# A change to a kernel

A Trainium2 kernel in raw Bass. Each change is traced through the code before it is run; then its result is given, and at the end why.

## The inputs

From the reference program:

~~~python
kernel_name = 'mk_recurrent_d1_jaxref_r8_8e566e'
~~~

The reference program's inputs, by name, type and shape:

~~~text
L0_attn_inputs: float32 [8, 512, 128]
L0_attn_W_qkv: float32 [128, 4096]
L0_attn_W_out: float32 [2048, 128]
L0_ffn_gate_w: float32 [128, 8]
L0_ffn_gate_b: float32 [8]
L0_ffn_w1: float32 [8, 128, 512]
L0_ffn_b1: float32 [8, 512]
L0_ffn_w2: float32 [8, 512, 128]
L0_ffn_b2: float32 [8, 128]
~~~

## The kernel

This version passes the check below. Parts that the changes do not touch are left out, as marked.

~~~python
from contextlib import ExitStack
import numpy as np
import concourse.bass as bass
from concourse import mybir
F32 = mybir.dt.float32
F16 = mybir.dt.float16
U32 = mybir.dt.uint32
BF16 = mybir.dt.bfloat16
ALU = mybir.AluOpType
ACT = mybir.ActivationFunctionType
AX_X = mybir.AxisListType.X
P = 128
NB, SEQ, D = 8, 512, 128
TOK = NB * SEQ
NT = TOK // P
QT = SEQ // P
E, FF = 8, 512
FC = FF // P
HQ, HKV, DH = 32, 16, 64
WS = 64.0
EPS = 1e-5
BIG = 1e30
GROUPS = [[(0, 0, 0)], [(0, 1, 0), (0, 3, 384)], [(0, 2, 0), (1, 2, 256)], [(1, 0, 0)],
          [(1, 1, 0), (1, 3, 384)]]
ROUNDS = [[(3, 0)], [(0, 0), (2, 128)], [(1, 0)]]
NR = len(ROUNDS)
NG = len(GROUPS)
SLOTS = 2
GB = SLOTS * NG
BODIES = NB * HKV // SLOTS
HALF = BODIES // 2
BLK = 256
BT = BLK // P
NBLK = (2 * TOK + E * (BLK - 1)) // BLK
LOAD, STEP, PARTS = 2, 4, 2
WORD = 8
NBLK += -NBLK % WORD
STEPS = NBLK // STEP
FILL_FROM = STEPS - 4
PAIRS = HKV // SLOTS
UNROLL = 2
G_USERS = [
# ... lines 43 to 51 left out
ORDER = [
    {
# ... lines 54 to 60 left out
        "ACT": [
            ("E0", 0, 5), ("E1", 0, 13), ("E2", 0, 17), ("Q1", 1, 22), ("A1", -1, 26), ("E3", 0, 30), ("E4", 0, 34),
            ("V0", 1, 38), ("K0", 2, 41), ("R0", 2, 45), ("E5", 0, 47), ("W0", 1, 51), ("E6", 0, 57), ("E7", 0, 61),
            ("Q0", 2, 70), ("A0", 0, 74), ("E8", 0, 77), ("E9", 0, 81), ("C0", 1, 89), ("C1", 1, 98),
        ],
        "DVE": [
            ("O0", -3, 0), ("B2", 1, 7), ("B3", 1, 12), ("N1", -1, 17), ("B4", 1, 23), ("B5", 1, 26), ("Q1", 1, 28),
            ("A1", -1, 33), ("B6", 1, 37), ("B7", 1, 42), ("V0", 1, 46), ("K0", 2, 50), ("B8", 1, 55),
            ("B9", 1, 60), ("N0", 0, 65), ("B10", 1, 72), ("B11", 1, 74), ("Q0", 2, 77), ("A0", 0, 81),
            ("B0", 2, 91), ("B1", 2, 95),
        ],
        "POOL": [
# ... lines 73 to 75 left out
        ],
        "SP": [
            ("W0", 1, 4), ("A0", -1, 13), ("Q0", 1, 33), ("K0", 2, 55), ("A1", -1, 64), ("Q1", 1, 78),
            ("K1", 2, 96),
        ],
    },
    {
        "PE": [
            ("S0", 0, 0), ("P9", -1, 3), ("S1", 0, 5), ("Q1", 1, 9), ("M2", 1, 13), ("S2", 0, 15), ("V0", 1, 18),
            ("S3", 0, 23), ("M3", 1, 26), ("S4", 0, 28), ("K0", 2, 32), ("S5", 0, 36), ("P0", 0, 39), ("P1", 0, 42),
            ("P2", 0, 44), ("P3", 0, 47), ("M4", 1, 49), ("S6", 0, 52), ("S7", 0, 55), ("P4", 0, 59), ("Q0", 2, 61),
            ("M5", 1, 66), ("S8", 0, 67), ("S9", 0, 70), ("O0", -2, 74), ("M0", 2, 83), ("C0", 1, 85),
            ("P5", 0, 87), ("P6", 0, 90), ("P7", 0, 92), ("P8", 0, 95), ("M1", 2, 97),
        ],
        "ACT": [
            ("E0", 0, 5), ("E1", 0, 10), ("Q1", 1, 15), ("E2", 0, 20), ("A1", -1, 25), ("E3", 0, 29), ("F0", 0, 33),
            ("V0", 1, 35), ("K0", 2, 38), ("T0", -3, 38), ("E4", 0, 42), ("F1", 0, 46), ("E5", 0, 48), ("E6", 0, 57), ("E7", 0, 61),
            ("Q0", 2, 67), ("A0", 0, 72), ("E8", 0, 75), ("E9", 0, 79), ("C0", 1, 89), ("C1", 1, 98),
        ],
        "DVE": [
            ("B2", 1, 1), ("B3", 1, 6), ("N1", -1, 11), ("B4", 1, 18), ("B5", 1, 20), ("Q1", 1, 23), ("A1", -1, 30),
            ("B6", 1, 35), ("B7", 1, 39), ("K0", 2, 43), ("V0", 1, 48), ("B8", 1, 54), ("B9", 1, 59), ("N0", 0, 64),
            ("B10", 1, 70), ("B11", 1, 73), ("Q0", 2, 75), ("A0", 0, 80), ("B0", 2, 87), ("B1", 2, 92),
            ("O0", -2, 96),
        ],
# ... lines 101 to 104 left out
        ],
        "SP": [
            ("A0", -1, 2), ("Q0", 1, 33), ("K0", 2, 51), ("A1", -1, 60), ("H0", -4, 60), ("Q1", 1, 76), ("K1", 2, 93),
        ],
    },
]
AHEAD = {"PE": ("K0", "Q0", "Q1", "V0"), "ACT": ("K0", "Q0", "Q1", "V0"), "DVE": ("K0", "Q0", "Q1", "V0"),
         "SP": ("K0", "K1", "Q0", "Q1"), "POOL": ()}
def alibi_slopes():
    base = 2.0 ** (-2.0 ** (-(np.log2(HQ) - 3)))
    return (base ** np.arange(1, HQ + 1, dtype=np.float32)).astype(np.float32)
def build(nc, x, w_qkv, w_out, gate_w, gate_b, w1, b1, w2, b2, out):
    slopes = [float(s) for s in alibi_slopes()]
    ctx = ExitStack()
    with ctx:
        def sb(name, shape, dt):
            return ctx.enter_context(nc.sbuf_tensor(name, shape, dt))
        def sem(name):
            return ctx.enter_context(nc.semaphore(name))
        X = sb("X", [P, NT, D], F32)
# ... lines 125 to 149 left out
        NSTG, CH = 3, 2048
# ... lines 151 to 178 left out
        HID = FC * BLK
# ... lines 180 to 183 left out
        ROUTE = 6 * NT * E + 2 * NBLK * E + E * TOK // BLK
# ... lines 185 to 193 left out
        POS = DH + 1
        MARKS = POS + 2
        SHIFT = ((0, 32), (64, 96))
        LATE = P - MARKS
        HIDE_K, HIDE_Q = 32768.0, -65504.0
        spread = [sb(f"spread{par}", [P, QT, P], F16) for par in range(UNROLL)]
        V_HI, V_LO = 2, 4 + SLOTS * DH
        VW = V_LO + SLOTS * DH
        OUT_COL, DEN_COL = (1, 0), (0, DH)
# ... lines 203 to 207 left out
        def piece(i):
            return flat[:, i * SEQ:(i + 1) * SEQ]
# ... lines 210 to 217 left out
        slot_x = nc.dram_tensor("slot_x", (NBLK * BLK, 2 * D), F16).ap()
        slot_y = nc.dram_tensor("slot_y", (NBLK * BLK, D), F32).ap()
        outs = ctx.enter_context(nc.psum_tensor("outs", [P, 1024], F32))
        ps = [ctx.enter_context(nc.psum_tensor(f"ps{i}", [P, 512], F32))[:, :] if i not in (4, 5)
# ... lines 222 to 231 left out
            fin fin_last outd""".split()
        s = {n: sem("s_" + n) for n in names}
        for step in ("scored", "exp", "lo", "valued"):
            for u in range(NG):
                s[f"{step}{u}"] = sem(f"s_{step}{u}")
        for sl in range(SLOTS):
            s[f"rough{sl}"] = sem(f"s_rough{sl}")
            for h in range(2):
                s[f"peak{sl}{h}"] = sem(f"s_peak{sl}{h}")
        block = ctx.enter_context(nc.Block())
        def upper(ap):
            return ap.bitcast(BF16).rearrange("p (c two) -> p c two", two=2)[:, :, 1]
        def need(eng, name, value):
            if not (isinstance(value, int) and value <= 0):
                eng.wait_ge(s[name], value)
        def group_done(eng, step, n, u):
            need(eng, f"{step}{u % NG}", n * SLOTS + u // NG + 1)
        def slot_scored(eng, n, sl):
            group_done(eng, "scored", n, sl * NG + NG - 1)
        bodies_of_half = [0, HALF]
        def one_window(engine_name, tasks, w, lo, hi, phase, late=(), part=None):
            table = ORDER[lo // HALF][engine_name]
            for name, off, at in table:
                n = w + off
                if name[0] not in tasks or name == "O0" and n in late or (isinstance(w, int) and not lo <= n < hi):
                    continue
                if isinstance(w, int) and n == lo and name in AHEAD[engine_name]:
                    continue
                if part is not None and FILL_AT.get(name, at) * part[1] // 100 != part[0]:
                    continue
                tasks[name[0]](n, (phase + off) % UNROLL, int(name[1:]))
                if "Y" in tasks and isinstance(n, int) and (name, n) in FIRST_ONES[engine_name]:
                    tasks["Y"](FIRST_ONES[engine_name].index((name, n)))
        FIRST_ONES = {"DVE": [("B1", 0), ("B5", 0), ("B9", 0), ("Q0", 1), ("B9", 1), ("B11", 1), ("B5", 2), ("B9", 2), ("B5", 3), ("B9", 3),
                              ("B5", 5), ("B9", 5), ("B5", 6), ("A1", HALF - 1)],
                      "PE": [("S2", 0)], "ACT": [("E3", 0)],
                      "POOL": [("L3", 0), ("L7", 0), ("L1", 1), ("L5", 1), ("L9", 1), ("L3", 2), ("L7", 2), ("L3", 3), ("L7", 3)]}
        CHOICES = 4
        FILL_AT = {"M0": 84, "B0": 85, "B1": 85, "M1": 95, "M2": 18, "B4": 18, "B5": 18, "M3": 35, "B6": 35, "B7": 35, "M4": 51,
                   "B8": 51, "B9": 51, "M5": 68, "B10": 68, "B11": 68}
        def go_ahead(engine_name, tasks, lo, hi):
            bodies_of_half[:] = lo, hi
            for name in AHEAD[engine_name]:
                tasks[name[0]](lo, lo % UNROLL, int(name[1:]))
        def enter_bodies(engine_name, tasks, lo, hi):
            bodies_of_half[:] = lo, hi
            for w in (lo - 2, lo - 1):
                one_window(engine_name, tasks, w, lo, hi, w)
        def run_bodies(eng, engine_name, tasks, lo, hi):
            start, end = lo + (max(TWICE) + UNROLL if lo == 0 else 2 * UNROLL), hi - (2 * UNROLL if lo == 0 else UNROLL)
            for w in range(lo, start):
                one_window(engine_name, tasks, w, lo, hi, w)
            with eng.Fori(start // UNROLL, end // UNROLL) as i_:
                for c in range(UNROLL):
                    one_window(engine_name, tasks, i_ * UNROLL + c, lo, hi, c)
            for w in range(end, hi):
                one_window(engine_name, tasks, w, lo, hi, w)
        def leave_bodies(engine_name, tasks, lo, hi, late=()):
            for w in (hi, hi + 1, hi + 2):
                one_window(engine_name, tasks, w, lo, hi, w, late)
        LATE_O = [w + next(off for name, off, _ in ORDER[0]["PE"] if name == "O0") for w in (HALF, HALF + 1, HALF + 2)]
        LATE_O = [n for n in LATE_O if n < HALF]
        def begin_half(engine_name, tasks, lo, hi, b):
            bodies_of_half[:] = lo, hi
            blocks = (STEPS - FILL_FROM) * STEP * PARTS
            apart = 2
            for i, name in enumerate(AHEAD[engine_name]):
                if apart * i == b:
                    tasks[name[0]](lo, lo % UNROLL, int(name[1:]))
            b -= apart * len(AHEAD["PE"])
            each = (blocks - apart * len(AHEAD["PE"])) // 2
            if b >= 0:
                one_window(engine_name, tasks, lo - 2 + b // each, lo, hi, lo + b // each, part=(b % each, each))
        def block_done(eng, step, j, c):
            need(eng, step, j * STEP + c + 1)
        def store_done(eng, j, c):
            need(eng, f"ystore{c % 2}", (j * (STEP // 2) + c // 2 + 1) * 16)
        def fill_part(j, c, g):
            return ((j - FILL_FROM) * STEP + c) * PARTS + g
        stage_of = [stage[:, i, :] for i in range(NSTG)]
        SPLITS = [
# ... lines 313 to 316 left out
        K_PART, V_PART, Q_PART = range(len(SPLITS))
        O_STEPS = 4
        ZERO = NBLK * BLK // P * 2 * D
        ZERO_ROW = NT * 2 * D
        ZERO_DMAS = -(-ZERO // ZERO_ROW)
        def wx_chunk(w, n):
            return w[:, bass.ds(n, 1), :, :].rearrange("p g a d -> p (g a d)")
        def split_hi(i):
            name, src, hi, _ = SPLITS[i]
            nc.scalar.wait_ge(s[name], 16)
            nc.scalar.activation(hi, src, ACT.Copy, scale=WS).then_inc(s["whi"], 1)
        def split_lo(i):
            _, src, hi, lo = SPLITS[i]
            nc.vector.wait_ge(s["whi"], i + 1)
            nc.vector.scalar_tensor_tensor(out=lo, in0=src, scalar=WS, in1=hi, op0=ALU.mult, op1=ALU.subtract)\
                .then_inc(s["wlo"], 1)
        L, t1, one1, L2, one2, cw = (lg[:, i, :, :] for i in range(6))
        rank_of, total_of = L, t1[:, 0, :]
        def over_e(a):
            return a.unsqueeze(2).to_broadcast([P, NT, E])
        ev = eidx[:, :].unsqueeze(1).to_broadcast([P, NT, E])
        RANK = E * FC
        M_ps, S_ps, O_ps, G_ps = ps[0:2], ps[2:4], ps[4:6], ps[6:8]
        def bank_of(name):
            users_of = G_USERS[bodies_of_half[0] // HALF]
            return next(G_ps[b] for b, users in enumerate(users_of) if name in [user for user, _ in users])
        def bank_free(n, name):
            users = next(users for users in G_USERS[bodies_of_half[0] // HALF] if name in [user for user, _ in users])
            i = [user for user, _ in users].index(name)
            for back in range(1, len(users) + 1):
                user, off = users[i - back]
                body = n + off - users[i][1] - (1 if back > i else 0)
                if isinstance(body, int) and not bodies_of_half[0] <= body < bodies_of_half[1]:
                    continue
                last_reader = {"Q0": "ql0", "Q1": "ql1", "K0": "kl", "V0": "vl", "O0": "acc", "C0": f"crow{SLOTS - 1}"}[user]
                need(nc.tensor, last_reader, body + 1)
                return
        LAST = NT - QT
        def finishes(n):
            return not isinstance(n, int) or n - HALF < LAST
        def pair_of(n, par):
            return n - HALF - par, (n - HALF) // UNROLL + 1
        def tiles_of(m, t, k=2):
            return m[:, bass.ds(t, k), :].rearrange("p t d -> p (t d)")
        FIRST_SENT, TWICE = 4, (6, 9, 12, 15, 18)
        SENDERS = range(FIRST_SENT, FIRST_SENT + NT - len(TWICE))
        def sent_with(n, par):
            if not isinstance(n, int):
                return [(n - FIRST_SENT + len(TWICE), par, (n - FIRST_SENT) // UNROLL)]
            if n not in SENDERS:
                return []
            t = n - FIRST_SENT + len([b for b in TWICE if b <= n])
            more = [(t - 1, UNROLL, TWICE.index(n))] if n in TWICE else []
            return more + [(t, n % UNROLL, (n - FIRST_SENT) // UNROLL)]
        def x_bank(q):
            return ps[4] if q == 0 else ps[q % 4]
        def round_of(j):
            sl, j = divmod(j, NR * 2)
            return sl, j // 2, j % 2
        def v_bank():
            return bank_of("V0")[:, :].rearrange("p (t c) -> p t c", t=QT)
        def kv_head(n, sl):
            return bass.ds(pair_index(n) * SLOTS + sl, 1)
        def pair_index(n):
            return n % PAIRS
        sums = outs[:, :].rearrange("p (h x) -> p h x", h=2)[:, :, 0:QT * (DH + 1)]\
            .rearrange("p h (t c) -> p h t c", c=DH + 1)
        def values_of(sl):
            return sums[:, :, :, OUT_COL[sl]:OUT_COL[sl] + DH]
        def by_head(m):
            return m.rearrange("p (t h d) -> p h t d", t=QT, h=2)
        def batch_index(n):
            return n // PAIRS
        COPIES = [(k_st[0][1], k_st[0][0]), (k_st[1][0], k_st[0][0]), (k_st[1][1], k_st[0][0]),
                  (q_st[1][0], q_st[0][0]), (q_st[1][1], q_st[0][1])]
        ROW_STEPS = 3 + 2 + 5 + 2 * 4
        ot = out.rearrange("b (t p) d -> p (b t) d", p=P)
        @block.sync
        def _(sp):
            xt = x.rearrange("b (t p) d -> p (b t) d", p=P)
            def inputs(c):
                sp.dma_start(X[:, 8 * c:8 * c + 8, :], xt[:, 8 * c:8 * c + 8, :]).then_inc(s[f"x{c}"], 16)
# ... lines 399 to 413 left out
            def stack_queries(n, _, sl):
                sp.wait_ge(s[f"ql{sl}"], n + 1)
                sp.nop(nofuse=True)
                slot_scored(sp, n - 1, sl)
                sp.nop(nofuse=True)
                for h in range(2):
                    hi, lo = (q_raw[sl][DH * h:DH * h + DH, part, :] for part in range(2))
                    sp.dma_start(q_st[sl][h][0:DH, :, :], hi.unsqueeze(1).to_broadcast([DH, 2, SEQ]))\
                      .then_inc(s[f"qst{sl}"], 16)
                    sp.dma_start(q_st[sl][h][DH:2 * DH, 0, :], lo).then_inc(s[f"qst{sl}"], 16)
            def stack_keys(n, par, sl):
                sp.wait_ge(s["kl"], n + 1)
                sp.nop(nofuse=True)
                slot_scored(sp, n - 2, sl)
                sp.nop(nofuse=True)
                raw = k_raw[DH * sl:DH * sl + DH, :, :]
                hi, to = raw[:, 0, :], k_st[par][sl]
                sp.dma_start(to[DH:2 * DH, 0, :], hi).then_inc(s[f"kst{sl}"], 16)
                sp.dma_start(to[0:DH, 0:2, :].rearrange("p a c -> p (a c)"),
                             raw.rearrange("p a c -> p (a c)")).then_inc(s[f"kst{sl}"], 16)
            def turn_out(n, par, sl):
                sp.wait_ge(s[f"al{sl}"], n + 1)
                sp.nop(nofuse=True)
                need(sp, "op", n - 1)
                sp.nop(nofuse=True)
                sp.dma_start_transpose(aT[par][sl].rearrange("p (t q) -> p t q", q=P), a16[sl]).then_inc(s[f"ta{sl}"], 16)
            w2_chunks = w2.rearrange("e (c p) d -> p (e c) d", p=P)
            def load_weights(n, _par, _):
                need(sp, "w_lo", n)
                sp.nop(nofuse=True)
                w1_chunk = w1[bass.ds(n // FC, 1), :, bass.ds(n % FC * P, P)].rearrange("a d f -> d (a f)")
                w2_chunk = w2_chunks[:, bass.ds(n, 1), :].rearrange("p a d -> p (a d)")
                for k, w in enumerate((w1_chunk, w2_chunk)):
                    sp.dma_start(wx_raw[:, k, :], w).then_inc(s["w_in"], 16)
            stacks = {"Q": stack_queries, "K": stack_keys, "A": turn_out}
            go_ahead("SP", stacks, 0, HALF)
            sp.wait_ge(s["attz"], 1)
            zx = slot_x.rearrange("(p a) d -> p (a d)", p=P)
            none = att[:, :, :].rearrange("p t d -> p (t d)").bitcast(F16)
            for c in range(0, ZERO, ZERO_ROW):
                k = min(ZERO_ROW, ZERO - c)
                sp.dma_start(zx[:, c:c + k], none[:, 0:k]).then_inc(s["zeros"], 16)
            enter_bodies("SP", {**stacks, "W": load_weights}, 0, HALF)
            run_bodies(sp, "SP", {**stacks, "W": load_weights}, 0, HALF)
            def load(j, b):
                block_done(sp, "hmm1", j, (b - 1) * LOAD - 1)
                rows = slot_x[bass.ds((j * STEP + b * LOAD) * BLK, LOAD * BLK), :]
                sp.dma_start_transpose(xgT[b % 2].rearrange("p k a q -> p (k a) q"),
                                       rows.rearrange("(q k) c -> q (k c)", k=LOAD * BT)).then_inc(s[f"xload{b % 2}"], 16)
            def store(j, c):
                block_done(sp, "yout", j, c)
                rows = slot_y[bass.ds((j * STEP + c // LOAD * LOAD) * BLK, LOAD * BLK), :]
                k = c % LOAD * BT
                sp.dma_start(rows.rearrange("(q k) d -> q k d", k=LOAD * BT)[:, k:k + BT, :], y_sb[:, c % 2, :, :])                  .then_inc(s[f"ystore{c % 2}"], 16)
            def loads_and_stores(j, c):
                if c % 2 == 1 and (not isinstance(j, int) or j < STEPS - 1):
                    load(j, c // 2 + 2)
                store(j, c - 1)
            for at in range(UNROLL):
                sp.wait_ge(s[f"sent{at}"], len([n for n in SENDERS if n % UNROLL == at]) * 32)
            sp.wait_ge(s[f"sent{UNROLL}"], len(TWICE) * 32)
            load(0, 0)
            leave_bodies("SP", {**stacks, "W": load_weights}, 0, HALF)
            load(0, 1)
            for c in range(1, STEP):
                loads_and_stores(0, c)
            for i_ in range(1, FILL_FROM):
                for c in range(STEP):
                    loads_and_stores(i_, c)
            for j in range(FILL_FROM, STEPS):
                for c in range(STEP):
                    loads_and_stores(j, c)
                    for g in range(PARTS):
                        begin_half("SP", stacks, HALF, BODIES, fill_part(j, c, g))
            store(STEPS - 1, STEP - 1)
            for c in range(4):
                sp.dma_start(X[:, 8 * c:8 * c + 8, :], xt[:, 8 * c:8 * c + 8, :]).then_inc(s["xend"], 16)
            def hand_out(n, par, _):
                if par == 1 and finishes(n):
                    t, pairs = pair_of(n, par)
                    sp.wait_ge(s["fin"], pairs)
                    sp.nop(nofuse=True)
                    sp.dma_start(ot[:, bass.ds(t, 2), :], X[:, bass.ds(t, 2), :]).then_inc(s["outd"], 16)
            def hand_out_or_leave(n, par, _):
                if not isinstance(n, int) or n != HALF + LAST - 1:
                    hand_out(n, par, 0)
            run_bodies(sp, "SP", {**stacks, "H": hand_out_or_leave}, HALF, BODIES)
            leave_bodies("SP", stacks, HALF, BODIES)
            hand_out(HALF + LAST - 1, 1, 0)
            sp.wait_ge(s["fin_last"], 1)
            sp.dma_start(ot[:, LAST:LAST + QT // 2, :], X[:, LAST:LAST + QT // 2, :]).then_inc(s["outd"], 16)
            sp.wait_ge(s["outd"], (LAST // 2 + 2) * 16)
        @block.gpsimd
        def _(pool):
            pool.memset(ident[:, :], 0.0).then_inc(s["small"], 1)
            pool.wait_ge(s["small"], 1)
            pool.affine_select(out=ident[:, :], in_=ident[:, :], compare_op=ALU.not_equal, fill=1.0,
                               base=0, pattern=[[-1, P]], channel_multiplier=1).then_inc(s["ident"], 1)
            pool.iota(kmask[:, :], [[1, SEQ]], base=-(SEQ - P), channel_multiplier=0,
                      allow_small_or_imprecise_dtypes=True).then_inc(s["small"], 1)
            pool.wait_ge(s["small"], 2)
            pool.affine_select(out=kmask[:, :], in_=kmask[:, :], compare_op=ALU.is_ge, fill=-BIG,
                               base=SEQ - P, pattern=[[-1, SEQ]], channel_multiplier=1).then_inc(s["consts"], 1)
            pool.tensor_copy(ident16[:, :], ident[:, :]).then_inc(s["rows"], 1)
            pool.memset(late_k[:, :], HIDE_K).then_inc(s["rows"], 1)
            pool.memset(late_q[:, :], 0.0).then_inc(s["rows"], 1)
            rows = 3
            def row(ins):
                nonlocal rows
                rows += 1
                ins.then_inc(s["rows"], 1)
                pool.wait_ge(s["rows"], rows)
            def keep_beyond(m, first):
                row(pool.affine_select(out=m, in_=m, compare_op=ALU.is_gt, fill=0.0, base=-first,
                                       pattern=[[0, m.shape[1] // P], [1, P]], channel_multiplier=-1))
            def mark(m, first):
                row(pool.affine_select(out=m, in_=m, compare_op=ALU.not_equal, fill=HIDE_Q, base=-first,
                                       pattern=[[0, m.shape[1] // P], [1, P]], channel_multiplier=-1))
            pool.wait_ge(s["rows"], rows)
            keep_beyond(late_k[:, :], LATE)
# ... lines 534 to 554 left out
            for col in (V_HI - 1, V_HI + SLOTS * DH):
                for par in range(2):
                    pool.memset(v_sp[par][:, :, col:col + 1], 1.0)
            for par in range(UNROLL):
                pool.memset(spread[par][:, :, :], 0.0)
            for i in range(WORD):
# ... lines 561 to 576 left out
            def in_between(k):
# ... lines 578 to 589 left out
                pool.wait_ge(s["small"], 4 + k)
                name, body = FIRST_ONES["POOL"][k + O_STEPS]
                group_done(pool, "lo", body, int(name[1:]))
                if k == 4:
                    lo = b2_row[32:33, :, :]
# ... lines 595 to 601 left out
            def indices(t, at):
                pool.tensor_copy(slot_now[at][:, :].unsqueeze(2), slot_of[:, :, bass.ds(t, 1)]).then_inc(s["ready"], 1)
            def slots(at, k):
                return bass.IndirectOffsetOnAxis(ap=slot_now[at][:, k:k + 1], axis=0)
            def send_ready(n, par, _):
                for t, at, used in sent_with(n, par):
                    if isinstance(t, int) and t == 0:
                        pool.wait_ge(s["routed"], 1)
                        pool.wait_ge(s["zeros"], 16 * ZERO_DMAS)
                    need(pool, f"sent{at}", used * 32)
                    pool.wait_ge(s["rhi"], t + 1)
                    pool.tensor_tensor(row_now[at][:, D:2 * D], mix[:, bass.ds(t, 1), :].rearrange("p a d -> p (a d)"),
                                       row_now[at][:, 0:D], ALU.subtract).then_inc(s["ready"], 1)
                    indices(t, at)
            def send(n, par, k):
                sent = [(t, at) for t, at, _ in sent_with(n, par) if (k, at) != (1, UNROLL)]
                if k == 1 and isinstance(n, int) and n - 1 in TWICE:
                    sent.append(sent_with(n - 1, 0)[0][:2])
                for t, at in sent:
                    pool.wait_ge(s["ready"], t * 2 + 2)
                    pool.nop(nofuse=True)
                    pool.indirect_dma_start(slot_x[:, :], slots(at, k), row_now[at][:, :], None).then_inc(s[f"sent{at}"], 16)
            def fetch_ready(n, par, _):
                t = n - HALF
                need(pool, "added", t - 1)
                indices(t, par)
            def fetch(n, par, k):
                t = n - HALF
                pool.wait_ge(s["ready"], HALF * 2 + t + 1)
                pool.nop(nofuse=True)
                pool.indirect_dma_start(y_now[k][par][:, :], None, slot_y[:, :], slots(par, k)).then_inc(s[f"got{k}{par}"], 16)
            def lo_part(n, _, u):
                group_done(pool, "exp", n, u)
                r = u % NG
                pool.tensor_tensor(t_lo[r], t_p[r], upper(t_p[r]), ALU.subtract).then_inc(s[f"lo{u % NG}"], 1)
            def weights_lo(n, _par, _):
                pool.wait_ge(s["w_hi"], n + 1)
                pool.tensor_tensor(wx_chunk(wx_lo, n), wx_raw[:, :, :].rearrange("p a d -> p (a d)"),
                                   wx_chunk(wx_hi, n), ALU.subtract).then_inc(s["w_lo"], 1)
            LAST_ADDS = (BODIES - 2, BODIES - 1)
            def add_or_leave(n, par, _):
                if not isinstance(n, int) or n not in LAST_ADDS:
                    add_expert(n, par, 0)
            def add_expert(n, par, _):
                t = n - HALF
                for k in range(2):
                    pool.wait_ge(s[f"weighed{k}"], t + 1)
                m = mix[:, bass.ds(t, 1), :].rearrange("p a d -> p (a d)")
                pool.tensor_tensor(m, m, y_now[1][par][:, :], ALU.add).then_inc(s["added"], 1)
            sends = {"L": lo_part, "I": send_ready, "D": send, "W": weights_lo}
            enter_bodies("POOL", sends, 0, HALF)
            run_bodies(pool, "POOL", {**sends, "Y": in_between}, 0, HALF)
            leave_bodies("POOL", sends, 0, HALF)
            for k in range(2):
                pool.wait_ge(s[f"ystore{k}"], NBLK // 2 * 16)
            def finish(n, par, k):
                if par == 0 or not finishes(n):
                    return
                t, pairs = pair_of(n, par)
# ... lines 661 to 676 left out
            def finish_or_leave(n, par, k):
                if not isinstance(n, int) or (n, k) != (HALF + LAST - 1, 2):
                    finish(n, par, k)
            fetches = {"L": lo_part, "I": fetch_ready, "D": fetch, "G": add_or_leave, "U": finish_or_leave}
            enter_bodies("POOL", fetches, HALF, BODIES)
            run_bodies(pool, "POOL", fetches, HALF, BODIES)
            leave_bodies("POOL", fetches, HALF, BODIES)
            for n in LAST_ADDS:
                add_expert(n, n % UNROLL, 0)
            finish(HALF + LAST - 1, 1, 2)
            last = tiles_of(mix, LAST, QT)
# ... lines 688 to 690 left out
        def _(pe):
            def three(dst, a_hi, a_lo, b_hi, b_lo, start=True, stop=True, shared_bank=False):
                pe.matmul(dst, a_hi, b_hi, start=start, stop=False, skip_group_check=shared_bank)
                pe.matmul(dst, a_hi, b_lo, start=False, stop=False, skip_group_check=shared_bank)
                return pe.matmul(dst, a_lo, b_hi, start=False, stop=stop, skip_group_check=shared_bank)
            def turn_inputs(q):
                for t in range(q * QT, (q + 1) * QT):
                    if q == 0 or t % 2 == 0:
                        pe.wait_ge(s["xnD"], t + 1 if q == 0 else QT + (t - QT) // 2 + 1)
                    else:
                        pe.wait_ge(s["xnA"], (t - QT) // 2 + 1)
                    mm = pe.transpose(x_bank(q)[:, (t % QT) * P:(t % QT + 1) * P], mix[:, t, :], ident[:, :])
                mm.then_inc(s["xtr"], 1)
            def queries(n, _, sl):
                bank_free(n, f"Q{sl}")
                if isinstance(n, int) and n == 0:
                    pe.wait_ge(s["wlo"], Q_PART + 1)
                w = bass.ds((pair_index(n) * SLOTS + sl) * P, P)
                tok = bass.ds(batch_index(n) * SEQ, SEQ)
                three(bank_of(f"Q{sl}")[:, :], wq_hi[:, w], wq_lo[:, w], xT_hi[:, tok], xT_lo[:, tok])\
                    .then_inc(s[f"qmm{sl}"], 1)
            def keys(n, _par, _):
                bank_free(n, "K0")
                if isinstance(n, int) and n == 0:
                    pe.wait_ge(s["wlo"], K_PART + 1)
                    pe.wait_ge(s["xlo"], 1)
                w = bass.ds(pair_index(n) * SLOTS * DH, SLOTS * DH)
                tok = bass.ds(batch_index(n) * SEQ, SEQ)
                three(bank_of("K0")[:, :], wk_hi[:, w], wk_lo[:, w], xT_hi[:, tok], xT_lo[:, tok])\
                    .then_inc(s["kmm"], 1)
            def vals(n, _par, _):
                bank_free(n, "V0")
                if isinstance(n, int) and n == 0:
                    pe.wait_ge(s["wlo"], V_PART + 1)
                w = bass.ds(pair_index(n) * SLOTS * DH, SLOTS * DH)
                tokens = bass.ds(batch_index(n) * SEQ, SEQ)
                x_hi, x_lo = xT_hi[:, tokens], xT_lo[:, tokens]
                for t in range(QT):
                    tok = slice(t * P, (t + 1) * P)
                    mm = three(bank_of("V0")[:, tok], x_hi[:, tok], x_lo[:, tok], wv_hi[:, w], wv_lo[:, w])
                mm.then_inc(s["vmm"], 1)
# ... lines 732 to 749 left out
            def turn_shifts(n, par, _):
                bank_free(n, "C0")
                for sl in range(SLOTS):
                    for h in range(2):
                        need(pe, f"peak{sl}{h}", (n + 1) * NR)
                for i in range(QT):
                    mm = pe.matmul(bank_of("C0")[:, i * P:(i + 1) * P], spread[par][:, i, :], ident16[:, :],
                                   start=True, stop=True)
                mm.then_inc(s["turnc"], 1)
# ... lines 759 to 831 left out
            def gate_products(q):
                pe.wait_ge(s["xlo"], q + 1)
                for t in range(q * QT, (q + 1) * QT):
                    gate_product(t)
            def gate_product(t):
                d = ps[5][:, t * E:(t + 1) * E]
                tok = slice(t * P, (t + 1) * P)
                pe.matmul(d, xT_hi[:, tok], gw16[:, 0, :], start=True, stop=False)
                pe.matmul(d, xT_hi[:, tok], gw16[:, 1, :], start=False, stop=False)
                pe.matmul(d, xT_lo[:, tok], gw16[:, 1, :], start=False, stop=False)
                mm = pe.matmul(d, xT_lo[:, tok], gw16[:, 0, :], start=False, stop=True)
                if t == NT - 1:
                    mm.then_inc(s["gate"], 1)
# ... lines 845 to 854 left out
            def ranks(_):
                pe.wait_ge(s["picked"], 1)
                pe.wait_ge(s["b1"], 1)
                rank = ps[4][:, RANK:RANK + (NT + 1) * E]
                pe.matmul(rank, tri[:, :], chosen[:, :, :].rearrange("p t e -> p (t e)"), start=True, stop=False,
                          skip_group_check=True)
                for t in range(NT):
                    mm = pe.matmul(rank[:, (t + 1) * E:].rearrange("p (t e) -> p t e", e=E), ones[:, :],
                                   chosen[:, t, :].unsqueeze(1).to_broadcast([P, NT - t, E]),
                                   start=False, stop=(t == NT - 1), skip_group_check=True)
                mm.then_inc(s["ranked"], 1)
# ... lines 866 to 871 left out
            def hidden(j, c, e, g):
                if g == 0:
                    need(pe, f"xload{c // LOAD % 2}", (j + c // STEP + 1) * 16)
                block_done(pe, f"gelu{g}", j, c - 1)
                k = c % LOAD * BT
                x_hi, x_lo = (xgT[c // LOAD % 2][:, k:k + BT, part, :] for part in range(2))
                for i in range(FC // PARTS):
                    w = bass.ds(e * FC + g * (FC // PARTS) + i, 1)
                    mm = three(S_ps[g][:, i * BLK:(i + 1) * BLK].rearrange("p (k q) -> p k q", k=BT),
                               wx_hi[:, w, 0, :].rearrange("p a d -> p (a d)"),
                               wx_lo[:, w, 0, :].rearrange("p a d -> p (a d)"), x_hi, x_lo)
                mm.then_inc(s[f"hmm{g}"], 1)
# ... lines 884 to 903 left out
            def expert_of(b):
                return pe.snap(expert[b % 4], min_val=0, max_val=E - 1)
            def number(b):
                if b % WORD == 0:
                    pe.reg_load(word[b // WORD % 2], blk_word[0:1, b // WORD:b // WORD + 1])
                pe.reg_alu(expert[b % 4], word[b // WORD % 2], 3 * (b % WORD), ALU.logical_shift_right)
                pe.reg_alu(expert[b % 4], expert[b % 4], E - 1, ALU.bitwise_and)
            def step_of(j, c, g):
                b = j * STEP + c
                if b + 1 < NBLK:
                    hidden(j, c + 1, expert_of(b + 1), g)
                down(j, c, expert_of(b), g)
                if g == 0 and b + 2 < NBLK:
                    number(b + 2)
# ... lines 918 to 922 left out
            for n in LATE_O[:-1]:
                project(n, n % UNROLL, 0)
            for sl in range(SLOTS):
                pe.wait_ge(s[f"al{sl}"], HALF)
            for c in range(STEP):
                for g in range(PARTS):
                    step_of(0, c, g)
                for n in {2: LATE_O[-1:]}.get(c, ()):
                    project(n, n % UNROLL, 0)
            for i_ in range(1, FILL_FROM):
                for c in range(STEP):
# ... lines 934 to 943 left out
            for j in range(FILL_FROM, STEPS):
                for c in range(STEP):
                    for g in range(PARTS):
                        step_of(j, c, g)
                        begin_half("PE", tasks, HALF, BODIES, fill_part(j, c, g))
            for g in range(PARTS):
                pe.wait_ge(s[f"gelu{g}"], NBLK)
            pe.wait_ge(s["yout"], NBLK)
            run_bodies(pe, "PE", tasks, HALF, BODIES)
            leave_bodies("PE", tasks, HALF, BODIES)
        @block.scalar
        def _(act):
            def roots(k, t0, t1):
                act.wait_ge(s["var"], k + 1)
                act.activation(rs[:, 1, t0:t1], rs[:, 0, t0:t1], ACT.Sqrt).then_inc(s["rstd"], 1)
            def turned_hi(q):
                act.wait_ge(s["xtr"], q + 1)
                act.copy(xT_hi[:, q * SEQ:(q + 1) * SEQ], x_bank(q)).then_inc(s["xhi"], 1)
            def norm_odd(q):
                for t in range(q * QT + 1, (q + 1) * QT, 2):
                    act.activation(mix[:, t, :], X[:, t, :], ACT.Identity, bias=rs[:, 4, t:t + 1],
                                   scale=rs[:, 2, t:t + 1]).then_inc(s["xnA"], 1)
            def q_hi(n, _, sl):
                act.wait_ge(s[f"qmm{sl}"], n + 1)
                need(act, f"qst{sl}", n * 64)
                need(act, f"rough{sl}", n * NR)
                act.activation(q_raw[sl][:, 0, :], bank_of(f"Q{sl}")[:, :], ACT.Copy,
                               scale=qscale[:, kv_head(n, sl)]).then_inc(s[f"qh{sl}"], 1)
            def k_hi_part(n, _par, _):
                act.wait_ge(s["kmm"], n + 1)
                for sl in range(SLOTS):
                    need(act, f"kst{sl}", n * 32)
                act.activation(k_raw[:, 0, :], bank_of("K0")[:, :], ACT.Copy, scale=1.0 / WS)\
                   .then_inc(s["kh"], 1)
            def v_hi_part(n, par, _):
                act.wait_ge(s["vmm"], n + 1)
                group_done(act, "valued", n - 2, GB - 1)
                act.activation(v_sp[par][:, :, V_HI:V_HI + SLOTS * DH], v_bank(),
                               ACT.Copy, scale=1.0 / WS).then_inc(s["vh"], 1)
            def gates(n, par, _):
                if finishes(n):
                    t, pairs = pair_of(n, par)
                    if par == 0:
                        act.wait_ge(s["added"], t + 2)
                        need(act, "gated", pairs - 1)
                        act.nop(nofuse=True)
                        act.activation(g_pair, tiles_of(mix, t), ACT.Tanh, scale=0.5).then_inc(s["tangent"], 1)
                    else:
                        act.wait_ge(s["tangent"], pairs)
                        act.activation(g_pair, g_pair, ACT.Identity, bias=half[:, 0:1], scale=0.5).then_inc(s["sigmoid"], 1)
            def out_hi(n, _, sl):
                if isinstance(n, int) and (n, sl) == (HALF - 1, 1):
                    act.preload_act_table(ACT.Gelu)
                act.wait_ge(s[f"nrm{sl}"], n + 1)
                need(act, f"ta{sl}", n * 16)
                if isinstance(n, int) and (n, sl) == (HALF, 0):
                    for k in range(2):
                        act.wait_ge(s[f"ystore{k}"], NBLK // 2 * 16)
                act.copy(by_head(a16[sl][:, 0:SEQ]), values_of(sl)).then_inc(s[f"ah{sl}"], 1)
            def shifts(n, _, sl):
                act.wait_ge(s["turnc"], n + 1)
                group_done(act, "scored", n - 1, sl * NG + NG - 1)
                for h in range(2):
                    ins = act.copy(q_st[sl][h][DH:DH + 1, 1, :], bank_of("C0")[SHIFT[sl][h]:SHIFT[sl][h] + 1, :])
                ins.then_inc(s[f"crow{sl}"], 1)
            def exponentials(n, _, u):
                sl, r = u // NG, u % NG
                group_done(act, "scored", n, u)
                group_done(act, "valued", n, u - NG)
                act.nop(nofuse=True)
                parts = [(0, 0, 256), (1, 256, 512)] if r == 2 else [(GROUPS[r][0][0], 0, 512)]
                for h, c0, c1 in parts:
                    e = act.activation(t_p[r][:, c0:c1], S_ps[u % 2][:, c0:c1], ACT.Exp,
                                       scale=slope[:, bass.ds(pair_index(n) * 2 * SLOTS + sl * 2 + h, 1)])
                e.then_inc(s[f"exp{r}"], 1)
            def weigh(n, par, k):
                t = n - HALF
                act.wait_ge(s[f"got{k}{par}"], (t // UNROLL + 1) * 16)
                y = y_now[k][par][:, :]
                to = mix[:, bass.ds(t, 1), :].rearrange("p a d -> p (a d)") if k == 0 else y
                act.activation(to, y, ACT.Copy, scale=top[:, 6 + k, bass.ds(t, 1)]).then_inc(s[f"weighed{k}"], 1)
            def weights_hi(n, _par, _):
                act.wait_ge(s["w_in"], (n + 1) * 32)
                raw = wx_raw[:, :, :].rearrange("p a d -> p (a d)")
                act.activation(wx_chunk(wx_hi, n), raw, ACT.Copy, scale=WS)
                act.activation(raw, raw, ACT.Copy, scale=WS).then_inc(s["w_hi"], 1)
            def send_hi(n, par, _):
                for t, at, used in sent_with(n, par):
                    need(act, f"sent{at}", used * 32)
                    act.copy(row_now[at][:, 0:D], mix[:, bass.ds(t, 1), :].rearrange("p a d -> p (a d)"))\
                       .then_inc(s["rhi"], 1)
# ... lines 1035 to 1047 left out
            roots(1, QT, NT)
            act.preload_act_table(ACT.Exp)
            act.wait_ge(s["norm"], 1)
            norm_odd(1)
# ... lines 1052 to 1060 left out
            def keep_ranks(_):
                act.wait_ge(s["ranked"], 1)
                act.copy(rank_of, ps[4][:, RANK:RANK + NT * E].rearrange("p (t e) -> p t e", e=E)).then_inc(s["kept"], 1)
                act.copy(total_of, ps[4][:, RANK + NT * E:RANK + (NT + 1) * E]).then_inc(s["kept"], 1)
                act.wait_ge(s["gap"], 1)
                act.activation(top[:, 5, :], top[:, 4, :], ACT.Exp).then_inc(s["topexp"], 1)
            enter_bodies("ACT", {**tasks, "W": weights_hi}, 0, HALF)
            act.wait_ge(s["consts"], 9)
            run_bodies(act, "ACT", {**tasks, "W": weights_hi, "R": send_hi, "Y": keep_ranks}, 0, HALF)
            leave_bodies("ACT", {**tasks, "W": weights_hi, "R": send_hi}, 0, HALF)
            word = [act.alloc_register(f"act_word{k}") for k in range(2)]
            expert = [act.alloc_register(f"act_expert{k}") for k in range(2)]
            def number(b):
                if b % WORD == 0:
                    act.reg_load(word[b // WORD % 2], blk_word[0:1, b // WORD:b // WORD + 1])
                act.reg_alu(expert[b % 2], word[b // WORD % 2], 3 * (b % WORD), ALU.logical_shift_right)
                act.reg_alu(expert[b % 2], expert[b % 2], E - 1, ALU.bitwise_and)
            def gelus(j, c, g):
                e = act.snap(expert[c % 2], min_val=0, max_val=E - 1)
                block_done(act, f"hmm{g}", j, c)
                block_done(act, f"hlo{g}", j, c - 2)
                for i in range(FC // PARTS):
                    f = g * (FC // PARTS) + i
                    ins = act.activation(h32[:, c % 2, f * BLK:(f + 1) * BLK], S_ps[g][:, i * BLK:(i + 1) * BLK],
                                         ACT.Gelu, bias=b1T[:, bass.ds(e * FC + f, 1)], scale=1.0 / WS)
                ins.then_inc(s[f"gelu{g}"], 1)
                if g == 0 and j * STEP + c + 1 < NBLK:
                    number(j * STEP + c + 1)
            def outputs(j, c):
                block_done(act, "ymm", j, c)
                store_done(act, j, c - 2)
                act.copy(y_sb[:, c % 2, :, :].rearrange("p t d -> p (t d)"), O_ps[c % 2][:, 0:BT * D])                   .then_inc(s["yout"], 1)
            act.wait_ge(s["numbered"], 1)
            number(0)
            for c in range(STEP):
                for g in range(PARTS):
                    gelus(0, c, g)
                if c == 1:
                    act.wait_ge(s["ta0"], HALF * 16)
                if c > 0:
                    outputs(0, c - 1)
            for i_ in range(1, FILL_FROM):
                for c in range(STEP):
                    for g in range(PARTS):
                        gelus(i_, c, g)
                    outputs(i_, c - 1)
            for j in range(FILL_FROM, STEPS):
                for c in range(STEP):
                    for g in range(PARTS):
                        gelus(j, c, g)
                        begin_half("ACT", tasks, HALF, BODIES, fill_part(j, c - 1, g))
                    outputs(j, c - 1)
            begin_half("ACT", tasks, HALF, BODIES, fill_part(STEPS - 1, STEP - 1, 0))
            outputs(STEPS - 1, STEP - 1)
            for g in range(1, PARTS):
                begin_half("ACT", tasks, HALF, BODIES, fill_part(STEPS - 1, STEP - 1, g))
            act.preload_act_table(ACT.Exp)
            run_bodies(act, "ACT", {**tasks, "F": weigh, "T": gates}, HALF, BODIES)
            leave_bodies("ACT", {**tasks, "F": weigh}, HALF, BODIES)
            act.wait_ge(s["added"], NT)
            act.activation(g_last[:, :], tiles_of(mix, LAST, QT), ACT.Tanh, scale=0.5).then_inc(s["tangent"], 1)
            act.wait_ge(s["tangent"], LAST // 2 + 1)
            act.activation(g_last[:, :], g_last[:, :], ACT.Identity, bias=half[:, 0:1], scale=0.5).then_inc(s["sigmoid"], 1)
            act.wait_ge(s["fin_last"], 2)
            act.dma_start(ot[:, LAST + QT // 2:NT, :], X[:, LAST + QT // 2:NT, :]).then_inc(s["outd"], 16)
        @block.vector
        def _(dve):
            nvec = 0
            def small(ins):
                nonlocal nvec
                nvec += 1
                ins.then_inc(s["stat"], 1)
                dve.wait_ge(s["stat"], nvec)
            for h in range(HQ):
                rows = slice(64 * (h % 2), 64 * (h % 2) + 64)
                dve.memset(qscale[rows, h // 2:h // 2 + 1], DH ** -0.5 / WS / slopes[h]).then_inc(s["scales"], 1)
            def statistics(t0, t1):
                nonlocal nvec
                for t in range(t0, t1):
                    dve.wait_ge(s[f"x{t // 8}"], 16)
                    dve.bn_stats(stats[:, t, :], X[:, t, :]).then_inc(s["stat"], 1)
                    nvec += 1
            def scales_of(k, t0, t1):
                dve.wait_ge(s["stat"], nvec)
                for t in range(t0, t1):
                    ins = dve.bn_aggr(mv[:, t, :], stats[:, t, :])
                small(ins)
                r = [rs[:, i, t0:t1] for i in range(5)]
                dve.tensor_scalar(r[0], mv[:, t0:t1, 1], EPS, None, ALU.add).then_inc(s["var"], 1)
                dve.wait_ge(s["rstd"], k + 1)
                small(dve.reciprocal(r[2], r[1]))
# ... lines 1152 to 1158 left out
            def norm_tiles(tiles):
                for t in tiles:
                    dve.tensor_scalar(mix[:, t, :], X[:, t, :], mv[:, t, 0:1], rs[:, 2, t:t + 1],
                                      ALU.subtract, ALU.mult).then_inc(s["xnD"], 1)
            def turned_lo(q):
                dve.wait_ge(s["xhi"], q + 1)
                cols = slice(q * SEQ, (q + 1) * SEQ)
                dve.tensor_tensor(xT_lo[:, cols], x_bank(q), xT_hi[:, cols], ALU.subtract).then_inc(s["xlo"], 1)
            def of_value(src, val):
                small(dve.tensor_reduce(val, src, AX_X, ALU.max))
                small(dve.tensor_tensor(t1, src, over_e(val), ALU.is_lt))
            def of_index(idx):
                small(dve.scalar_tensor_tensor(out=t1, in0=t1, scalar=float(E), in1=ev, op0=ALU.mult, op1=ALU.add))
                small(dve.tensor_reduce(idx, t1, AX_X, ALU.min))
# ... lines 1173 to 1243 left out
            def peaks(n, par, j):
# ... lines 1245 to 1247 left out
                if j < 2:
                    need(dve, "turnc", n - UNROLL + 1)
                    dve.nop(nofuse=True)
                for i, c0 in ROUNDS[r]:
# ... lines 1252 to 1256 left out
            def q_lo(n, _, sl):
                dve.wait_ge(s[f"qh{sl}"], n + 1)
                dve.scalar_tensor_tensor(
                    out=q_raw[sl][:, 1, :], in0=bank_of(f"Q{sl}")[:, :], scalar=qscale[:, kv_head(n, sl)],
                    in1=q_raw[sl][:, 0, :], op0=ALU.mult, op1=ALU.subtract).then_inc(s[f"ql{sl}"], 1)
            def k_lo_part(n, _par, _):
                dve.wait_ge(s["kh"], n + 1)
                dve.scalar_tensor_tensor(out=k_raw[:, 1, :], in0=bank_of("K0")[:, :], scalar=1.0 / WS,
                                         in1=k_raw[:, 0, :], op0=ALU.mult, op1=ALU.subtract)\
                   .then_inc(s["kl"], 1)
            def v_lo_part(n, par, _):
                dve.wait_ge(s["vh"], n + 1)
                dve.scalar_tensor_tensor(
                    out=v_sp[par][:, :, V_LO:VW], in0=v_bank(),
                    scalar=1.0 / WS, in1=v_sp[par][:, :, V_HI:V_HI + SLOTS * DH],
                    op0=ALU.mult, op1=ALU.subtract).then_inc(s["vl"], 1)
            def out_lo(n, _, sl):
                dve.wait_ge(s[f"ah{sl}"], n + 1)
                dve.tensor_tensor(by_head(a16[sl][:, SEQ:2 * SEQ]), values_of(sl), by_head(a16[sl][:, 0:SEQ]),
                                  ALU.subtract).then_inc(s[f"al{sl}"], 1)
            def normalise(n, _, sl):
                group_done(dve, "valued", n, sl * NG + NG - 1)
                dve.reciprocal(rden[:, sl, :, :], sums[:, :, :, DEN_COL[sl]]).then_inc(s[f"rd{sl}"], 1)
                dve.wait_ge(s[f"rd{sl}"], n + 1)
                v = values_of(sl)
                dve.tensor_tensor(v, v, rden[:, sl, :, :].unsqueeze(3).to_broadcast([P, 2, QT, DH]), ALU.mult)\
                   .then_inc(s[f"nrm{sl}"], 1)
            def accumulate(n, _par, _):
                dve.wait_ge(s["op"], n + 1)
                a = att[:, bass.ds(batch_index(n) * QT, QT), :].rearrange("p t d -> p (t d)")
                dve.scalar_tensor_tensor(out=a, in0=bank_of("O0")[:, :], scalar=1.0 / WS, in1=a, op0=ALU.mult,
                                         op1=ALU.add).then_inc(s["acc"], 1)
# ... lines 1289 to 1318 left out
            dve.wait_ge(s["attz"], 1)
            enter_bodies("DVE", {**tasks, "Y": choose}, 0, HALF)
            dve.wait_ge(s["zeros"], 16 * ZERO_DMAS)
            run_bodies(dve, "DVE", {**tasks, "Y": lambda k: route(k - CHOICES)}, 0, HALF)
            leave_bodies("DVE", {**tasks, "Y": lambda k: route(k - CHOICES)}, 0, HALF, late=LATE_O)
            def parts(j, c, g):
                cols = slice(g * HID // PARTS, (g + 1) * HID // PARTS)
                block_done(dve, f"gelu{g}", j, c)
                block_done(dve, "ymm", j, c - 2)
                dve.tensor_copy(h_hi[:, c % 2, cols], h32[:, c % 2, cols]).then_inc(s["hhi"], 1)
                dve.wait_ge(s["hhi"], (j * STEP + c) * PARTS + g + 1)
                dve.tensor_tensor(h_lo[:, c % 2, cols], h32[:, c % 2, cols], h_hi[:, c % 2, cols], ALU.subtract)                   .then_inc(s[f"hlo{g}"], 1)
# ... lines 1331 to 1348 left out
            dve.wait_ge(s["gated"], LAST // 2 + 1)
            dve.wait_ge(s["acc"], BODIES - 1)
            dve.wait_ge(s["xend"], 64)
            xx, a, m = (tiles_of(v, LAST, QT) for v in (X, att, mix))
# ... lines 1353 to 1355 left out
            dve.wait_ge(s["partial"], 2)
            dve.wait_ge(s["op"], BODIES)
            for c in range(2):
                cols = slice(c * SEQ // 2, (c + 1) * SEQ // 2)
# ... lines 1360 to 1363 left out
_INS = ["L0_attn_inputs", "L0_attn_W_qkv", "L0_attn_W_out", "L0_ffn_gate_w", "L0_ffn_gate_b",
        "L0_ffn_w1", "L0_ffn_b1", "L0_ffn_w2", "L0_ffn_b2"]
def kernel(**inputs):
# ... lines 1367 to 1372 left out
    for name in _INS:
        a = _np.ascontiguousarray(inputs[name])
        arrays[f"in_{name}"] = a
        args.append(nc.dram_tensor(f"in_{name}", a.shape, _mybir.dt.from_np(a.dtype), kind="ExternalInput").ap())
    out = nc.dram_tensor("out_x", (NB, SEQ, D), F32, kind="ExternalOutput").ap()
# ... lines 1378 to 1381 left out
~~~

## The check

Each version is built for the chip and then run in the instruction-level simulator with its race detector on. The run must end, and the outputs must be finite and agree with the reference within bounds. A version can fail by a data race, a semaphore race, a deadlock, NaN or inf, wrong values, a read of memory that it has not written, or a refusal by the build. The simulator fills memory that was never written with NaN and refuses most reads of bytes that still belong to an earlier tile. The race detector takes semaphore waits and drains, with what follows from them, as order. Queue order serves between TensorE's matmuls and transposes, except in the row-tile case below; on another engine it does not order a compute instruction's write after an earlier compute instruction's read, whatever the distance. It also counts as data races, when nothing orders them, two engines on one PSUM bank and 32-partition quadrant, reads included; two matmuls from different row tiles of one tiling mode into one bank and quadrant; and two Pool instructions in which different Q7 cores both read or both write the same 16 partitions, the cores being counted from each operand's start partition. A wait on an engine's compute instruction covers its earlier compute instructions. Most reads of SBUF or PSUM bytes last written under another tensor's name are refused, padding included.

## Change 1, to the kernel above

~~~diff
--- before.py
+++ after.py
@@ -262,9 +262,10 @@
                 tasks[name[0]](n, (phase + off) % UNROLL, int(name[1:]))
                 if "Y" in tasks and isinstance(n, int) and (name, n) in FIRST_ONES[engine_name]:
                     tasks["Y"](FIRST_ONES[engine_name].index((name, n)))
-        FIRST_ONES = {"DVE": [("B1", 0), ("B5", 0), ("B9", 0), ("Q0", 1), ("B9", 1), ("B11", 1), ("B5", 2), ("B9", 2), ("B5", 3), ("B9", 3),
+        FIRST_ONES = {"SP": [("A1", HALF), ("A1", HALF + 1), ("A0", HALF + 2), ("A1", HALF + 2)],
+                      "DVE": [("B1", 0), ("B5", 0), ("B9", 0), ("Q0", 1), ("B9", 1), ("B11", 1), ("B5", 2), ("B9", 2), ("B5", 3), ("B9", 3),
                               ("B5", 5), ("B9", 5), ("B5", 6), ("A1", HALF - 1)],
-                      "PE": [("S2", 0)], "ACT": [("E3", 0)],
+                      "PE": [("S2", 0)], "ACT": [("E3", 0), ("C1", HALF + 1)],
                       "POOL": [("L3", 0), ("L7", 0), ("L1", 1), ("L5", 1), ("L9", 1), ("L3", 2), ("L7", 2), ("L3", 3), ("L7", 3)]}
         CHOICES = 4
         FILL_AT = {"M0": 84, "B0": 85, "B1": 85, "M1": 95, "M2": 18, "B4": 18, "B5": 18, "M3": 35, "B6": 35, "B7": 35, "M4": 51,
@@ -486,7 +487,7 @@
                     for g in range(PARTS):
                         begin_half("SP", stacks, HALF, BODIES, fill_part(j, c, g))
             store(STEPS - 1, STEP - 1)
-            for c in range(4):
+            def inputs_again(c):
                 sp.dma_start(X[:, 8 * c:8 * c + 8, :], xt[:, 8 * c:8 * c + 8, :]).then_inc(s["xend"], 16)
             def hand_out(n, par, _):
                 if par == 1 and finishes(n):
@@ -497,7 +498,7 @@
             def hand_out_or_leave(n, par, _):
                 if not isinstance(n, int) or n != HALF + LAST - 1:
                     hand_out(n, par, 0)
-            run_bodies(sp, "SP", {**stacks, "H": hand_out_or_leave}, HALF, BODIES)
+            run_bodies(sp, "SP", {**stacks, "H": hand_out_or_leave, "Y": inputs_again}, HALF, BODIES)
             leave_bodies("SP", stacks, HALF, BODIES)
             hand_out(HALF + LAST - 1, 1, 0)
             sp.wait_ge(s["fin_last"], 1)
@@ -1110,12 +1111,18 @@
                         gelus(j, c, g)
                         begin_half("ACT", tasks, HALF, BODIES, fill_part(j, c - 1, g))
                     outputs(j, c - 1)
+            act.preload_act_table(ACT.Exp)
             begin_half("ACT", tasks, HALF, BODIES, fill_part(STEPS - 1, STEP - 1, 0))
             outputs(STEPS - 1, STEP - 1)
             for g in range(1, PARTS):
                 begin_half("ACT", tasks, HALF, BODIES, fill_part(STEPS - 1, STEP - 1, g))
-            act.preload_act_table(ACT.Exp)
-            run_bodies(act, "ACT", {**tasks, "F": weigh, "T": gates}, HALF, BODIES)
+            def weigh_first(_):
+                for k in range(2):
+                    weigh(HALF, HALF % UNROLL, k)
+            def weigh_other(n, par, k):
+                if not isinstance(n, int) or n != HALF:
+                    weigh(n, par, k)
+            run_bodies(act, "ACT", {**tasks, "F": weigh_other, "T": gates, "Y": weigh_first}, HALF, BODIES)
             leave_bodies("ACT", {**tasks, "F": weigh}, HALF, BODIES)
             act.wait_ge(s["added"], NT)
             act.activation(g_last[:, :], tiles_of(mix, LAST, QT), ACT.Tanh, scale=0.5).then_inc(s["tangent"], 1)
~~~

### Trace

1. Hunks in order.
- FIRST_ONES gains an "SP" list of four entries and a second "ACT" entry, ("C1", HALF + 1).
- The SP loop reloading X (`xend` +16 each, four times) becomes `inputs_again(c)`.
- SP's second `run_bodies` gets "Y": inputs_again.
- ACT `preload_act_table(ACT.Exp)` moves ahead of the last `begin_half`/`outputs` group.
- ACT gets `weigh_first` and `weigh_other`. These touch `got{k}{par}`, `weighed{k}`, `mix` tile 0 and `y_now[k][0]`.

2. Constants: BODIES = 8·16/2 = 64, HALF = 32, NT = 32, LAST = 28, UNROLL = 2. In the second half, `start = lo + 2 * UNROLL` = 36, so windows 32..35 are Python ints. `Fori` covers 36..61, and 62, 63 follow as ints.

3. Do all four reloads get issued, each once? SP's ORDER[1] has ("A0", -1, 2) and ("A1", -1, 60).
- w=32: n=31, below lo, skipped.
- w=33: A0 n=32 is not listed; A1 n=32 gives Y(0).
- w=34: A0 n=33 is not listed; A1 n=33 gives Y(1).
- w=35: A0 n=34 gives Y(2); A1 n=34 gives Y(3).

All of these are int windows, so `isinstance(n, int)` holds. Indices 0..3 match c = 0..3, covering X[:, 0:32] in four slices of eight tiles. `xend` totals 64, which DVE's `dve.wait_ge(s["xend"], 64)` needs. The first-half SP calls and `begin_half("SP", stacks, ...)` carry no "Y", so nothing is issued twice.

4. Can a reload overwrite X after it was updated, or while it is being handed out? The first hand-out is H0 with offset -4. It acts only for par 1, so n=33 at w=37, and it first waits on `fin` ≥ 1. The reloads are issued in w=33..35. `finish` is partly left out (lines 661 to 676), so its own wait on `xend` is not visible. The printed DVE wait is for the full 64, which is sound whatever order the four DMAs complete in. The Trainium skill, on DMA, says completion is not FIFO per issuing engine and that only the full count means the data landed. The number and size of the increments are unchanged, so any wait on the total keeps its meaning.

5. Old readers of X under its own name are `statistics`, `norm_tiles` and `norm_odd`, all before the first half. SP has since waited on `sent*`, `hmm1`, `yout` and `al*`, all downstream of the normalised input. The reload is now issued after even more waits than before, so the write after read is no weaker.

6. Does the later reload close a cycle? Y(3) follows `sp.wait_ge(s["al1"], 35)`. That comes from DVE A1 of body 34 at w=35, then ACT A1, then N1, then `valued` of all ten groups of body 34, then POOL's `lo_part` for body 34. A deadlock would need POOL to sit in `finish` on `xend` before its L tasks of body 34. POOL's table for this half is left out. `finish` returns for par 0, so its first body is 33. The gates that go with it are T0 at offset -3: Tanh for n=32 at w=35 and Identity for n=33 at w=36. A finish step using that gate therefore comes no earlier than about w=36. Even an ungated step at offset -2 would fall in w=35, while PE runs body 34's P8 at w=34 (95) and P9 at w=35 (3), so the L tasks belong to w=34 or its edge. Only a `finish` step at offset -1 would close the cycle, and the printed offsets do not point there.

7. Do SP's later tasks change order? Q0, Q1, K0, K1 and A keep their order; the plain DMAs only sit between them. A transpose next to an ordinary DMA needs nothing, by the Trainium skill's DMA page, and no second transpose stream is added.

8. Exp preload: is any Gelu left behind it? The last `gelus(j, c, g)` is inside the `for j in range(FILL_FROM, STEPS)` loop, with j = STEPS-1, c = 3, g = 0, 1. The moved line stands after that loop. What follows is `outputs`, an `act.copy`, plus `begin_half` tasks for n ≥ 32 from windows 30 and 31. In ACT's table those are Q, K, V, C: Copy activations and copies. The Trainium skill's ScalarE page puts copy in every set as a cheap function, so both tables serve them. Exponentials have offset 0, so they start in `run_bodies`, after the load. This closes.

9. `weigh_first`: when does it fire? ACT's ORDER[1] has ("C1", 1, 98), so n=33 at w=32, the last entry of that int window. In `begin_half`, windows 30 and 31 give at most n=32 for C1. In the first half, `lo <= n < hi` excludes 33, so `keep_ranks` is not called a second time. `weigh_other` skips F0 and F1 only for n=32; body 33 follows at w=33. Each weigh runs once, in body order, so `weighed{k}` still reaches t + 1 for tile t. In `leave_bodies`, F0 and F1 give n ≥ 64 and are skipped, so the plain `weigh` there does nothing.

10. Parity and buffers: HALF % UNROLL = 0, so `got00` and `got10` are awaited at (0 // 2 + 1)·16 = 16, the same as before. `fetch_ready` for body 34 reuses parity 0 and waits `added` ≥ 1, which needs tile 0's add, which needs both `weighed` ≥ 1. `y_now` and `mix` thus keep their order across engines.

11. Can delaying tile 0 to the end of w=32 deadlock? ACT now passes V0, K0, E4..E9, Q0, A0, C0 and C1 before weighing. E5 waits on `valued0`, hence on POOL's L0 of body 32. POOL's G of body 32 waits on `weighed`. If G preceded L0..L4 in w=32 there would be a cycle. G's offset is left out, but LAST_ADDS holds exactly bodies 62 and 63 to be done after `leave_bodies`, and T0 waits `added` ≥ t + 2 three windows late. Both fit an add one or two windows behind. At w=33 or later, nothing ACT runs before `weigh_first` depends on that add: the C1 wait on `turnc` ≥ 34 comes from peaks and PE's C0 at 85, within w=32. T0 of n=32 is at w=35. No cycle follows from the printed lines.

12. Weighing: every new call has its trigger in an int window, runs once, and keeps counts and operands. The riskiest new access is the late X reload against POOL's `finish`; the full `xend` count and the position of A1 for body 34, ahead of the gated steps, close it as far as the lines show. The remaining doubt is a hang through POOL's unseen table. The forecast is a pass.

Verdict before the run: it passes the check (chance of passing: 85 in 100).

### Result

The version passed the check. It also gave the right result on a Trainium2 chip.

## Why change 1 passed

A near version deadlocked:

~~~text
DeadlockException: Deadlock detected!
simulate(): machine quiescent with 5 timeline(s) still parked — deadlock:
  The program has branches, so an instruction said to be still to come may never run.
  Core 0: PL is stuck at I-3117 (EventSemaphore, just before kernel.py:677): s_xend (Sem152) is 48 and must be >= 64. Everything found on this core that adds to it has run; SP I-1511 (DMACopy, kernel.py:491) is the last in program order.
[cut]
~~~

From that version to this one:

~~~diff
--- before.py
+++ after.py
@@ -263,5 +263,5 @@
                 if "Y" in tasks and isinstance(n, int) and (name, n) in FIRST_ONES[engine_name]:
                     tasks["Y"](FIRST_ONES[engine_name].index((name, n)))
-        FIRST_ONES = {"SP": [("A1", HALF + c) for c in range(4)],
+        FIRST_ONES = {"SP": [("A1", HALF), ("A1", HALF + 1), ("A0", HALF + 2), ("A1", HALF + 2)],
                       "DVE": [("B1", 0), ("B5", 0), ("B9", 0), ("Q0", 1), ("B9", 1), ("B11", 1), ("B5", 2), ("B9", 2), ("B5", 3), ("B9", 3),
                               ("B5", 5), ("B9", 5), ("B5", 6), ("A1", HALF - 1)],
~~~

The easiest break is the `"Y"` hook: it fires only if `isinstance(n, int)` and `(name, n) in FIRST_ONES[engine_name]`. That rule comes from the code.

In the second half `start` is `lo + 2 * UNROLL` = 36, so windows 32 to 35 are traced with ints, and from 36 to 61 the loop index is an expression. SP's table has `("A0", -1, 2)` and `("A1", -1, 60)`. Body 32's A1 therefore fires in window 33, body 33's in 34, and body 34's A0 and A1 both in 35. Those are the four calls of `inputs_again`, which together raise `xend` by 64.

The near version listed `("A1", HALF + c) for c in range(4)`. Its fourth entry, body 35, falls in window 36, inside `Fori`, so that call is never emitted. Three DMAs give 3 × 16 = 48. The message says `s_xend` is 48, must be >= 64, and that everything found which adds to it has run: an increment missing from the program, which no timing could supply. The line `("A0", HALF + 2), ("A1", HALF + 2)` supplies it while the index is still an int.

The other risk, POOL waiting on `xend` before SP can issue the last reload, did not occur in the run.

The trace in hindsight. Steps 2 and 3 decided it: step 2 set the int windows at 32 to 35, and step 3 ran all four `inputs_again` triggers through them and reached 64, the count that the near version missed by one reload of 16. Step 8 lists too much behind the moved load: the two `begin_half` calls left are parts 10 and 11 of window 31, which hold only C0 and C1 of body 32. Step 6 rested on the left-out `finish` and POOL table; its argument that no cycle closes was a guess about offsets, and the pass settles it for this version. The near version's message shows that a POOL instruction does wait on `xend` for the full 64, which step 4 could not see. Step 11 likewise guessed POOL's G offset; the pass settles that no deadlock arises from weighing body 32 late.

To carry over. When work is moved into a hook that fires only for compile-time body numbers, subtract each entry's table offset from its body and check that the window lies outside the dynamic loop. Then count the increments emitted against the full value awaited.
